# A change to a kernel

A Trainium2 kernel in Tile. Each change is traced through the code before it is run; then its result is given, and at the end why.

## The inputs

From the reference program:

~~~python
kernel_name = 'mk_seq_postln_d2_jaxref_r8_69c835'
~~~

The reference program's inputs, by name, type and shape:

~~~text
L0_attn_x: float32 [8, 256, 256]
L0_attn_W_Q: float32 [16, 128, 256]
L0_attn_W_K: float32 [16, 128, 256]
L0_attn_W_V: float32 [16, 128, 256]
L0_attn_W_O: float32 [16, 256, 128]
L0_ffn_gate_w: float32 [256, 32]
L0_ffn_wg: float32 [32, 256, 96]
L0_ffn_wu: float32 [32, 256, 96]
L0_ffn_wd: float32 [32, 96, 256]
L0_ffn_sg: float32 [256, 192]
L0_ffn_su: float32 [256, 192]
L0_ffn_sd: float32 [192, 256]
L1_attn_in_proj_w: float32 [1160, 256]
L1_attn_conv_w: float32 [640, 4]
L1_attn_conv_b: float32 [640]
L1_attn_dt_bias: float32 [8]
L1_attn_A_log: float32 [8]
L1_attn_D: float32 [8]
L1_attn_norm_w: float32 [512]
L1_attn_out_proj_w: float32 [256, 512]
L1_ffn_gate_w: float32 [16, 256]
L1_ffn_expert_up_w: float32 [16, 352, 256]
L1_ffn_expert_down_w: float32 [16, 256, 176]
L1_ffn_shared_up_w: float32 [704, 256]
L1_ffn_shared_down_w: float32 [256, 352]
~~~

## The kernel

This version passes the check below. Parts that the changes do not touch are left out, as marked.

~~~python
# ... lines 1 to 5 stand in the diff
from concourse import mybir
from concourse.masks import make_identity
from concourse._compat import with_exitstack
F32 = mybir.dt.float32
I32 = mybir.dt.int32
AF = mybir.ActivationFunctionType
ALU = mybir.AluOpType
AX = mybir.AxisListType
PSUM = bass.MemoryType.PSUM
P = 128
DM = 256
KC = DM // P
NB, SEQ = 8, 256
GT = 4
GN = GT * P
NG = NB * SEQ // GN
LN_EPS = 1e-5
NH = 16
QH = 4
NTOK = NB * SEQ
# ... lines 26 to 29 left out
class Moe:
    def __init__(self, name, n, f, top, halves):
        self.name, self.n, self.f, self.top = name, n, f, top
        self.halves, self.fh = halves, f // halves
        self.all = n + 2
        self.tiles = (NTOK * top - n) // P + n
        self.rows = n * NTOK + (self.tiles - NTOK * top // P) * P
        self.sure = -(-((NG - 1) * GN * top - n * (P - 1)) // P)
        self.per, self.dper = KC * 2 * f, halves * DM
NOWHERE = 1 << 20
ROW = DM + 2
M0 = Moe("m0", E0, F0, TOP0, 1)
M1 = Moe("m1", E1, F1, TOP1, 2)
ED = 512
HS, PD, ND = 8, 64, 64
PROJ = 2 * ED + 2 * ND + HS
RMS_EPS = 1e-6
CONV0, NORM0, DRES0, DTB0, ALOG0, NPAR = 0, 30, 34, 38, 46, 54
@with_exitstack
def kernel_body(
    ctx: ExitStack,
    tc: tile.TileContext,
    x_in: bass.AP,
    w_heads: bass.AP,
    w_v: bass.AP,
    gate0: bass.AP,
    w_gu0: bass.AP,
    w_dn0: bass.AP,
    w_in: bass.AP,
    w_out: bass.AP,
    params: bass.AP,
    gate1: bass.AP,
    w_gu1: bass.AP,
    w_dn1: bass.AP,
    out: bass.AP,
):
    nc = tc.nc
    const = ctx.enter_context(tc.tile_pool(name="const", bufs=1))
    xpool = ctx.enter_context(tc.tile_pool(name="x", bufs=1))
    small = ctx.enter_context(tc.tile_pool(name="small", bufs=3))
    psum = ctx.enter_context(tc.tile_pool(name="psum", bufs=2, space=PSUM))
    dram = ctx.enter_context(
        tc.tile_pool(name="dram", bufs=1, space=bass.MemoryType.DRAM)
    )
    BANKS = {"a": 3, "b": 2, "c": 2, "d": 1}
    def bank(tag, name):
        return psum.tile([P, 512], F32, name=name, tag=tag, bufs=BANKS[tag])
    x_rows = x_in.rearrange("b s d -> (b s) d")
    out_rows = out.rearrange("b s d -> (b s) d")
    def group_view(rows, g):
        return rows[g * GN : (g + 1) * GN, :].rearrange("(t p) d -> p t d", p=P)
    xg = []
    for g in range(NG):
        xt = xpool.tile([P, GT, DM], F32, name=f"x{g}", tag=f"x{g}")
        xg.append(xt)
    nc.sync.dma_start(xg[0], group_view(x_rows, 0))
    ident = const.tile([P, P], F32, name="ident", tag="ident")
    make_identity(nc, ident)
    cmask = const.tile([P, 3 * P], F32, name="cmask", tag="cmask")
    nc.gpsimd.memset(cmask, 0.0)
    tri = const.tile([P, 3 * P], F32, name="tri", tag="tri")
    nc.gpsimd.memset(tri, 1.0)
    for c in (0, 2):
        cols = slice(c * P, (c + 1) * P)
        nc.gpsimd.affine_select(
            out=cmask[:, cols], in_=cmask[:, cols], compare_op=ALU.is_ge,
            fill=-1e9, base=0, pattern=[[-1, P]], channel_multiplier=1,
        )
        nc.gpsimd.affine_select(
            out=tri[:, cols], in_=tri[:, cols], compare_op=ALU.is_ge,
            fill=0.0, base=0, pattern=[[1, P]], channel_multiplier=-1,
        )
    low = const.tile([P, 2 * P], F32, name="low", tag="low")
    nc.gpsimd.memset(low, 1.0)
    nc.gpsimd.affine_select(
        out=low[:, P:], in_=low[:, P:], compare_op=ALU.is_gt,
        fill=0.0, base=0, pattern=[[-1, P]], channel_multiplier=1,
    )
    ones = const.tile([P, P], F32, name="ones", tag="ones")
    nc.gpsimd.memset(ones, 1.0)
    root = const.tile([P, GT], F32, name="root", tag="root")
# ... lines 111 to 122 left out
    for m in (M0, M1):
        d = disp[m.name] = {}
        new = lambda shape, name, dt=F32: const.tile(
            shape, dt, name=f"{m.name}{name}", tag=f"{m.name}{name}"
# ... lines 127 to 148 left out
    def blank_buckets(m, blank):
        flat = disp[m.name]["xs"].rearrange("r d -> (r d)")
        many = blank.shape[1]
        total, step = m.rows * ROW, P * 60 * ROW
        for at in range(0, total, step):
# ... lines 154 to 165 left out
    w_gate1 = load_gate(gate1, E1, "w_gate1")
    def transposed_x(g, xtpool):
        xT = xtpool.tile([P, KC, GN], F32, name=f"xT{g}", tag="xT")
        for k in range(KC):
            ps = bank("a", f"xTp{g}_{k}")
            for t in range(GT):
                nc.tensor.transpose(
                    ps[:, t * P : (t + 1) * P], xg[g][:, t, k * P : (k + 1) * P], ident
                )
            nc.any.tensor_copy(xT[:, k, :], ps)
        return xT
    def layernorm(g, t):
        x = xg[g][:, t, :]
        st = small.tile([P, 6], F32, name="st", tag="st")
        nc.vector.bn_stats(st, x)
        mv = small.tile([P, 2], F32, name="mv", tag="mv")
        nc.vector.bn_aggr(mv, st)
        rstd = small.tile([P, 1], F32, name="rstd", tag="rstd")
        nc.vector.tensor_scalar_add(rstd, mv[:, 1:2], LN_EPS)
        nc.gpsimd.tensor_tensor(rstd, rstd, root[:, :1], ALU.pow)
        nc.vector.tensor_scalar(x, x, mv[:, 0:1], rstd, ALU.subtract, ALU.mult)
    SYNC, NOSYNC = (
# ... lines 188 to 190 left out
    def unordered(ins, key, done):
# ... lines 192 to 195 left out
        if len(done) > 1:
            tc.add_manual_dep(ins.ins, done[0].ins.name, NOSYNC, reason="behind the first")
        done.append(ins)
    def after_all(ins, first, done):
        if first is None:
            for w in done:
                tc.add_manual_dep(ins.ins, w.ins.name, SYNC, reason="reads what was written")
            return ins
        tc.add_manual_dep(ins.ins, first.ins.name, NOSYNC, reason="behind the first")
        return first
    def route(m, g, wgate, combine):
        d, n, top = disp[m.name], m.n, m.top
        xT = turned.tile([P, KC, GN], F32, name=f"{m.name}xT{g}", tag=f"xT{g}")
# ... lines 209 to 228 left out
        before = small.tile([P, GT, n], F32, name="before", tag="before", bufs=1)
# ... lines 230 to 245 left out
        wide = [P, top, GT, n]
# ... lines 247 to 257 left out
        each = small.tile(wide, F32, name="each", tag="each", bufs=1)
# ... lines 259 to 261 left out
        rows = small.tile([P, top, GT], I32, name=f"{m.name}rows", tag="rows", bufs=2)
# ... lines 263 to 268 left out
        for t in range(GT):
# ... lines 270 to 279 left out
            for k in range(top):
                ins = nc.gpsimd.indirect_dma_start(
# ... lines 282 to 288 left out
    def sure_tiles(m):
        d, n = disp[m.name], m.n
        d["before_last"] = len(d["scatters"])
        wide = [P, n, NTOK // P]
        cnt = bank("a", f"{m.name}cnt0")[:, :n]
        nc.tensor.matmul(cnt, lhsT=ones, rhs=d["run"], start=True, stop=True)
        over = small.tile(wide, F32, name="over", tag="each", bufs=1)
        nc.vector.tensor_tensor(
            over, cnt.unsqueeze(2).broadcast_to(wide),
            steps[:, 1:].unsqueeze(1).broadcast_to(wide), ALU.is_ge,
        )
        nt = small.tile([P, n], F32, name="nt", tag="nt", bufs=1)
        nc.vector.tensor_reduce(nt, over, AX.X, ALU.add)
        yield
        upto = small.tile([P, n], F32, name="upto", tag="upto", bufs=1)
        nc.vector.tensor_tensor_scan(upto, ones[:, :n], nt, 0.0, ALU.mult, ALU.add)
        done = small.tile([P, n], F32, name=f"{m.name}done", tag="done", bufs=1)
        d["done"] = done
        prev = small.tile([P, n], F32, name="prev", tag="prev", bufs=1)
        nc.vector.tensor_sub(prev, upto, nt)
        nc.vector.tensor_scalar_min(prev, prev, float(m.sure))
        nc.vector.tensor_scalar_min(done, upto, float(m.sure))
        nc.vector.tensor_sub(done, done, prev)
        yield from tile_table(m, 0, nt, upto, None)
    def other_tiles(m):
        d, n = disp[m.name], m.n
        wide = [P, n, NTOK // P]
# ... lines 316 to 335 left out
        off = small.tile([P, 1], F32, name="off", tag="off", bufs=1)
        nc.vector.tensor_reduce(off, cur, AX.X, ALU.add)
        yield from tile_table(m, 1, nt, upto, off)
    def tile_table(m, which, nt, upto, off):
# ... lines 340 to 342 left out
        col = small.tile([P, 4], F32, name="col", tag="col", bufs=1)
# ... lines 344 to 356 left out
        ps = bank("a", f"{m.name}tab{which}")
# ... lines 358 to 370 left out
    def load_weights(m, gu, dn, pool, lo, hi, parts, name):
        w = pool.tile([P, (hi - lo) * (m.per + m.dper)], F32, name=name, tag="w")
        at = (hi - lo) * m.per
# ... lines 374 to 383 left out
    class Experts:
        def __init__(self, m, sb):
            self.m, self.sb = m, sb
        def turned(self, x, name):
# ... lines 388 to 392 left out
            xT = self.sb.tile([P, KC, P], F32, name=f"{name}xT", tag="xT")
# ... lines 394 to 429 left out
        def shared(self, g, w, between=None):
# ... lines 431 to 434 left out
            for s in range(len(todo) + 2):
                if s < len(todo):
                    t, i = todo[s]
                    xT = disp[self.m.name]["xT"][g][:, :, t * P : (t + 1) * P]
# ... lines 439 to 442 left out
                if s >= 2 and s % 2 == 1:
                    t = todo[s - 2][0]
                    parts = [(hT.pop(s - 3), slice(0, 1)), (hT.pop(s - 2), slice(1, 2))]
# ... lines 446 to 450 left out
        def routed(self, w):
            m, d = self.m, disp[self.m.name]
            wgu, wdn = w
            rows, experts, xl, xT, h, hT = {}, {}, {}, {}, {}, {}
            first = {}
            why = "the table's entries are bounded by how it is made"
            MANY = 32
            def load(c, i, engine, top):
                which, at, end = (0, i, m.sure) if i < m.sure else (1, i - m.sure, m.tiles - m.sure)
                end = min(end, at + MANY)
                _, got = nc.values_load_multi_w_load_instructions(
# ... lines 462 to 464 left out
                return dict(zip(range(i, i + end - at), got))
            AHEAD = 8
            for s in range(-AHEAD, m.tiles + 2):
                i = s + AHEAD
                if i < m.tiles:
                    if i == m.sure:
                        while extras:
                            extra()
                    if i not in rows:
                        rows.update(load(1, i, mybir.EngineType.SP, m.rows - P))
                    xl[i] = self.sb.tile([P, ROW], F32, name=f"{m.name}xl{i}", tag="xl", bufs=14)
                    ins = nc.sync.dma_start(xl[i], d["xs"][bass.ds(rows[i], P), :])
                    part = i < m.sure
                    sent = d["scatters"][: d["before_last"]] if part else d["scatters"]
                    if part:
                        tc.declare_no_dep(
                            ins.ins, group=f"{m.name}xs", reason="rows of other tokens",
                            keep=[] if part in first else [w.ins for w in sent],
                        )
                    first[part] = after_all(ins, first.get(part), sent)
                i = s + 3
                if 0 <= i < m.tiles:
                    xT[i] = self.turned(xl[i], f"{m.name}{i}")
                i = s + 2
                if 0 <= i < m.tiles:
                    if i not in experts:
                        experts.update(load(0, i, mybir.EngineType.PE, m.n - 1))
                    h[i] = self.hidden(xT.pop(i), wgu, bass.ds(experts[i], 1), f"{m.name}{i}")
                i = s
                if 0 <= i < m.tiles:
                    hT[i] = self.turned_hidden(h.pop(i), f"{m.name}{i}")
                i = s - 2
                if 0 <= i < m.tiles:
                    y = self.down([(hT.pop(i), bass.ds(experts[i], 1))], wdn, f"{m.name}{i}")
                    row = xl.pop(i)
                    ys = self.sb.tile([P, DM], F32, name=f"{m.name}ys{i}", tag="ys", bufs=4)
                    nc.scalar.activation(ys, y, AF.Copy, scale=row[:, DM + 1 :])
                    ins = nc.gpsimd.indirect_dma_start(
                        out=d["ys"],
                        out_offset=bass.IndirectOffsetOnAxis(
                            ap=row[:, DM : DM + 1].bitcast(I32), axis=0
                        ),
                        in_=ys, in_offset=None, bounds_check=NTOK * m.top - 1, oob_is_err=False,
                    )
                    unordered(ins, f"{m.name}ys", d["results"])
                extra()
    def results(m, g, t):
        d, i = disp[m.name], g * GT + t
        gy = rowpool.tile([P, m.top, DM], F32, name=f"{m.name}gy{g}_{t}", tag="r")
        ins = nc.sync.dma_start(
            gy,
            d["ys"][i * P * m.top : (i + 1) * P * m.top, :].rearrange(
                "(p k) d -> p k d", k=m.top
            ),
# ... lines 519 to 529 stand in the diff
        for t in range(GT):
            best = small.tile([P, 8], F32, name="best", tag="best")
            nc.vector.max(best, scores[:, t, :n_exp])
            nc.vector.memset(best[:, top:], -1.0)
            nc.vector.match_replace(rest[:, t, :], best, scores[:, t, :], -2.0)
            if t % 2 == 1:
                yield
        mask = small.tile([P, GT, n_exp], F32, name="mask", tag="mask", bufs=1)
        nc.vector.tensor_single_scalar(mask, rest[:, :, :n_exp], -2.0, ALU.is_equal)
        cw = small.tile([P, GT, n_exp], F32, name="cw", tag="cw", bufs=1)
        nc.vector.tensor_mul(cw, scores[:, :, :n_exp], mask)
        tot = small.tile([P, GT], F32, name="tot", tag="tot")
        nc.vector.tensor_reduce(tot, cw, AX.X, ALU.add)
        nc.vector.tensor_scalar_add(tot, tot, 1e-20)
        nc.vector.reciprocal(tot, tot)
        nc.vector.tensor_mul(cw, cw, tot.unsqueeze(2).broadcast_to([P, GT, n_exp]))
        return cw, mask
    def combine0(lg):
        sc = small.tile([P, GT, E0 + 8 - TOP0], F32, name="sc0", tag="sc", bufs=1)
# ... lines 549 to 551 left out
        nc.scalar.activation(s, s, AF.Exp, scale=-1.0)
        yield
        nc.vector.tensor_scalar_add(s, s, 1.0)
        nc.vector.reciprocal(s, s)
        yield
        return (yield from top_weights(sc, E0, TOP0))
    def combine1(lg):
        wide = [P, GT, E1]
        mx = small.tile([P, GT], F32, name="mx", tag="mx")
        nc.vector.tensor_reduce(mx, lg, AX.X, ALU.max)
        ex = small.tile(wide, F32, name="ex", tag="ex", bufs=1)
        nc.vector.tensor_sub(ex, lg, mx.unsqueeze(2).broadcast_to(wide))
        nc.scalar.activation(ex, ex, AF.Exp)
        yield
        den = small.tile([P, GT], F32, name="den", tag="den")
        nc.vector.tensor_reduce(den, ex, AX.X, ALU.add)
        nc.vector.reciprocal(den, den)
        nc.vector.tensor_mul(ex, ex, den.unsqueeze(2).broadcast_to(wide))
        per = E1 // NGRP1
        gs = small.tile([P, GT, NGRP1 + 8 - TOPG1], F32, name="gs", tag="gs", bufs=1)
        nc.vector.memset(gs[:, :, NGRP1:], -1.0)
        nc.vector.tensor_reduce(
            gs[:, :, :NGRP1], ex.rearrange("p t (g e) -> p t g e", e=per), AX.X, ALU.max
        )
        gm = small.tile([P, GT, NGRP1 + 8 - TOPG1], F32, name="gm", tag="gm", bufs=1)
        for t in range(GT):
# ... lines 578 to 580 left out
            nc.vector.match_replace(gm[:, t, :], best, gs[:, t, :], 2.0)
        yield
        nc.vector.tensor_single_scalar(gm, gm, 1.5, ALU.is_gt)
        sc = small.tile([P, GT, E1 + 8 - TOP1], F32, name="sc1", tag="sc", bufs=1)
# ... lines 585 to 593 left out
    extras = []
    def extra():
        while extras:
            try:
                next(extras[0])
                return
            except StopIteration:
                extras.pop(0)
    SCALE = 1.0 / math.sqrt(P)
    w_head = {}
    turned = ctx.enter_context(tc.tile_pool(name="turned", bufs=1))
    rowpool = ctx.enter_context(tc.tile_pool(name="rows", bufs=4))
    wshared = ctx.enter_context(tc.tile_pool(name="wshared", bufs=1))
    with ExitStack() as st:
        xtpool = st.enter_context(tc.tile_pool(name="xT", bufs=2))
# ... lines 609 to 615 left out
        for q in range(NH // QH):
            at = NH * 6 * P + q * KC * QH * P
# ... lines 618 to 644 left out
        def project_qk(g, h, xT):
            got = []
            for i in range(2):
                ps = bank("a", f"qkp{g}_{h}_{i}")
                for k in range(KC):
                    at = (2 * i + k) * P
# ... lines 651 to 661 left out
        def probabilities(g, h, b, qT, kT):
            c0 = b * SEQ
# ... lines 664 to 674 left out
            total = small.tile([P, 2], F32, name=f"total{g}_{h}_{b}", tag="total")
            pr = pp.tile([P, 3 * P], F32, name=f"pr{g}_{h}_{b}", tag="pr", bufs=5)
            for i, cols in enumerate((slice(0, P), slice(P, 3 * P))):
                nc.vector.tensor_tensor_reduce(
                    out=neg[:, cols], in0=sc[:, cols], in1=cmask[:, cols],
                    scale=-SCALE, scalar=3.0e38, op0=ALU.add, op1=ALU.min,
                    accum_out=least[:, i : i + 1],
                )
                nc.scalar.activation(
                    pr[:, cols], neg[:, cols], AF.Exp, bias=least[:, i : i + 1],
                    scale=-1.0, accum_out=total[:, i : i + 1],
# ... lines 686 to 690 left out
        def attend(g, h, b, pr, vs, zps):
# ... lines 692 to 698 left out
            cols = slice((h % QH) * P, (h % QH + 1) * P)
# ... lines 700 to 720 left out
        for g in range(NG):
            xT = transposed_x(g, xtpool)
            waiting, zs, zps = [], [], None
            def second_half():
                nonlocal zs, zps
                h, b, pr, vs = waiting.pop(0)
# ... lines 727 to 729 left out
                if b == 1:
                    z = zp.tile([P, GN], F32, name=f"z{g}_{h}", tag="z")
                    nc.scalar.copy(z, zps)
                    zs.append(z)
# ... lines 734 to 736 left out
            for h in range(NH):
                if h % QH == 0:
                    vs = project_v(g, h // QH, xT)
                qT, kT = project_qk(g, h, xT)
                for b in range(2):
                    waiting.append((h, b, probabilities(g, h, b, qT, kT), vs))
                    if len(waiting) > LAG:
                        second_half()
                    extra()
            while waiting:
                second_half()
            extras.append(route(M0, g, w_gate0, combine0))
            if g == NG - 2:
                extras.append(sure_tiles(M0))
        extras.append(other_tiles(M0))
    sw = ctx.enter_context(tc.tile_pool(name="ssmw", bufs=1))
    par = sw.tile([P, NPAR], F32, name="par", tag="par")
    win = sw.tile([P, KC, PROJ], F32, name="win", tag="win")
    wout = sw.tile([P, ED // P, DM], F32, name="wout", tag="wout")
    a_neg = sw.tile([P, HS], F32, name="a_neg", tag="a_neg")
    def load_mixer():
        nc.sync.dma_start(par, params)
        nc.sync.dma_start(win, w_in)
        nc.sync.dma_start(wout, w_out)
    def mixer_weights():
        for j in range(ED // P):
            nc.vector.tensor_scalar_mul(
                wout[:, j, :], wout[:, j, :], par[:, NORM0 + j : NORM0 + j + 1]
            )
        nc.scalar.activation(a_neg, par[:, ALOG0 : ALOG0 + HS], AF.Exp)
        nc.vector.tensor_scalar_mul(a_neg, a_neg, -1.0)
    def mixture(m, gu, dn, wsh, early, late):
        with ExitStack() as st:
            sb = st.enter_context(tc.tile_pool(name=f"{m.name}sb", bufs=4))
            wpool = st.enter_context(tc.tile_pool(name=f"{m.name}w", bufs=1))
# ... lines 772 to 774 left out
                ex.shared(g, wsh)
            if m is M0:
                load_mixer()
            ex.routed(w)
            late(ex)
    first = {}
    def after0(ex):
        for g in range(NG - 1, NG):
            ex.shared(g, wsh0)
        mixer_weights()
        for t in range(3):
# ... lines 786 to 818 stand in the diff
                for k in range(KC):
                    nc.tensor.matmul(
                        ps[:, t * HS : (t + 1) * HS], lhsT=xT[:, k, t * P : (t + 1) * P],
# ... lines 822 to 828 stand in the diff
                par[:, DTB0 : DTB0 + HS].unsqueeze(1).broadcast_to(shape),
# ... lines 830 to 836 stand in the diff
            nc.vector.tensor_mul(z, z, u)
            z2 = new("dtz2")
            nc.vector.tensor_mul(z2, z, z)
            s = new("dts")
            nc.vector.tensor_scalar_mul(s, z2, 1.0 / 17.0)
            for k in (15, 13, 11, 9, 7, 5, 3):
                nc.vector.scalar_tensor_tensor(s, s, 1.0 / k, z2, ALU.add, ALU.mult)
            nc.vector.scalar_tensor_tensor(s, s, 1.0, z, ALU.add, ALU.mult)
            dt = new("dt")
            nc.vector.tensor_scalar_max(dt, v, 0.0)
            nc.vector.scalar_tensor_tensor(dt, s, 2.0, dt, ALU.mult, ALU.add)
# ... lines 848 to 1017 stand in the diff
        ahead = [results(M1, *at) for at in tiles[:3]]
        todo = iter(range(len(tiles)))
        def finish(n):
            for i in range(n):
                i = next(todo)
                g, t = tiles[i]
                combined(M1, g, t, ahead.pop(0))
                nc.sync.dma_start(out_rows[i * P : (i + 1) * P, :], xg[g][:, t, :])
                if i + 3 < len(tiles):
                    ahead.append(results(M1, *tiles[i + 3]))
        ex.shared(NG - 2, wsh1, lambda: finish(2))
        ex.shared(NG - 1, wsh1, lambda: finish(1))
        finish(GT)
    mixture(M1, w_gu1, w_dn1, wsh1, NG - 2, after1)
def _rows(w):
    return w.reshape(KC, P, w.shape[1]).transpose(1, 0, 2)
def _experts(wg, wu, wd, halves):
    n, _, f = wg.shape
    gu = np.concatenate([wg, wu], axis=2).reshape(n, KC, P, 2 * f).transpose(2, 0, 1, 3)
    dn = wd.reshape(n, halves, f // halves, DM).transpose(2, 0, 1, 3)
    return gu.reshape(P, -1), dn.reshape(f // halves, -1)
def _layouts(i):
    i = {k: np.asarray(v) for k, v in i.items()}
    heads = np.concatenate(
        [
            i["L0_attn_W_Q"].reshape(NH, P, KC, P).transpose(0, 3, 2, 1).reshape(NH, P, DM),
            i["L0_attn_W_K"].reshape(NH, P, KC, P).transpose(0, 3, 2, 1).reshape(NH, P, DM),
# ... lines 1045 to 1048 left out
    w_v = (
        i["L0_attn_W_V"].reshape(NH // QH, QH, P, KC, P).transpose(0, 4, 3, 1, 2)
        .reshape(NH // QH, P, KC, QH * P)
    )
    split = lambda w: w.reshape(DM, 2, -1).transpose(1, 0, 2)
    both = lambda a, b: np.concatenate([a, b], axis=0)
    gu0, dn0 = _experts(
        both(i["L0_ffn_wg"], split(i["L0_ffn_sg"])),
        both(i["L0_ffn_wu"], split(i["L0_ffn_su"])),
        both(i["L0_ffn_wd"], i["L0_ffn_sd"].reshape(2, F0, DM)), M0.halves,
    )
    up, down = i["L1_ffn_expert_up_w"].transpose(0, 2, 1), i["L1_ffn_expert_down_w"]
    sup, sdown = i["L1_ffn_shared_up_w"].T, i["L1_ffn_shared_down_w"]
    gu1, dn1 = _experts(
        both(up[:, :, :F1], split(sup[:, :SH1])), both(up[:, :, F1:], split(sup[:, SH1:])),
        both(down.transpose(0, 2, 1), sdown.T.reshape(2, F1, DM)), M1.halves,
    )
    conv = np.concatenate([i["L1_attn_conv_w"], i["L1_attn_conv_b"][:, None]], axis=1)
    params = np.zeros((P, NPAR), conv.dtype)
    for c in range(4):
        params[:, CONV0 + 5 * c : CONV0 + 5 * c + 5] = conv[c * P : (c + 1) * P]
    for c in range(2):
        at = CONV0 + 5 * (4 + c)
        params[:ND, at : at + 5] = conv[ED + c * ND : ED + (c + 1) * ND]
    params[:, NORM0 : NORM0 + 4] = i["L1_attn_norm_w"].reshape(4, P).T
    params[:, DRES0 : DRES0 + 4] = np.repeat(i["L1_attn_D"], PD).reshape(4, P).T
    params[:, DTB0 : DTB0 + HS] = i["L1_attn_dt_bias"][None, :]
    params[:, ALOG0 : ALOG0 + HS] = i["L1_attn_A_log"][None, :]
    return {
        "x": i["L0_attn_x"],
        "w_heads": heads,
        "w_v": w_v,
        "gate0": _rows(i["L0_ffn_gate_w"]),
        "w_gu0": gu0,
        "w_dn0": dn0,
        "w_in": _rows(i["L1_attn_in_proj_w"].T),
        "w_out": i["L1_attn_out_proj_w"].T.reshape(ED // P, P, DM).transpose(1, 0, 2),
        "params": params,
        "gate1": _rows(i["L1_ffn_gate_w"].T),
# ... lines 1088 to 1090 left out
def kernel(**inputs):
    import concourse.bacc as bacc
    from concourse.bass_utils import run_bass_kernel_spmd
    nc = bacc.Bacc("TRN2", target_bir_lowering=False, num_devices=1)
    arrays, args = {}, []
    for name, a in _layouts(inputs).items():
        a = np.ascontiguousarray(a)
        arrays[f"in_{name}"] = a
        args.append(
            nc.dram_tensor(
                f"in_{name}", a.shape, mybir.dt.from_np(a.dtype), kind="ExternalInput"
            ).ap()
        )
    args.append(nc.dram_tensor("out", (NB, SEQ, DM), F32, kind="ExternalOutput").ap())
# ... lines 1105 to 1107 left out
    return r.results[0]["out"]
~~~

## The check

Each version is built for the chip and then run in the instruction-level simulator with its race detector on. The run must end, and the outputs must be finite and agree with the reference within bounds. A version can fail by a data race, a semaphore race, a deadlock, NaN or inf, wrong values, a read of memory that it has not written, or a refusal by the build. The simulator fills memory that was never written with NaN and refuses most reads of bytes that still belong to an earlier tile. Tile gives a tile its slot at its first write; tiles of one tag take their slots in the order in which the code first writes them, while other ready work may be reordered; a deadlock over slots is found when the kernel is built. The race detector takes semaphore waits and drains, with what follows from them, as order. Queue order serves between TensorE's matmuls and transposes, except in the row-tile case below; on another engine it does not order a compute instruction's write after an earlier compute instruction's read, whatever the distance. It also counts as data races, when nothing orders them, two engines on one PSUM bank and 32-partition quadrant, reads included; two matmuls from different row tiles of one tiling mode into one bank and quadrant; and two Pool instructions in which different Q7 cores both read or both write the same 16 partitions, the cores being counted from each operand's start partition. A wait on an engine's compute instruction covers its earlier compute instructions. Most reads of SBUF or PSUM bytes last written under another tensor's name are refused, padding included.

## Change 1, to the kernel above

~~~diff
--- before.py
+++ after.py
@@ -1,5 +1,6 @@
 import math
 from contextlib import ExitStack
+from fractions import Fraction
 import numpy as np
 import concourse.bass as bass
 import concourse.tile as tile
@@ -519,11 +520,26 @@
         )
         d["first"] = after_all(ins, d["first"], d["results"])
         return gy
+    def normed(g, t):
+        x = xg[g][:, t, :]
+        st = small.tile([P, 6], F32, name="st", tag="st")
+        nc.vector.bn_stats(st, x)
+        mv = small.tile([P, 2], F32, name="mv", tag="mv")
+        nc.vector.bn_aggr(mv, st)
+        rstd = small.tile([P, 1], F32, name="rstd", tag="rstd")
+        nc.vector.tensor_scalar_add(rstd, mv[:, 1:2], LN_EPS)
+        nc.gpsimd.tensor_tensor(rstd, rstd, root[:, :1], ALU.pow)
+        off = small.tile([P, 1], F32, name="off", tag="lnoff")
+        nc.vector.scalar_tensor_tensor(off, mv[:, 0:1], -1.0, rstd, ALU.mult, ALU.mult)
+        nc.scalar.activation(x, x, AF.Identity, bias=off, scale=rstd)
     def combined(m, g, t, gy):
-        total = small.tile([P, DM], F32, name=f"{m.name}sum{g}_{t}", tag="each", bufs=1)
-        nc.vector.tensor_reduce(total, gy.rearrange("p k d -> p d k"), AX.X, ALU.add)
-        nc.vector.tensor_add(xg[g][:, t, :], xg[g][:, t, :], total)
-        layernorm(g, t)
+        half = m.top // 2
+        x = xg[g][:, t, :]
+        nc.vector.tensor_add(gy[:, :half, :], gy[:, :half, :], gy[:, half:, :])
+        nc.vector.tensor_add(x, x, gy[:, 0, :])
+        for k in range(1, half):
+            nc.vector.tensor_add(x, x, gy[:, k, :])
+        normed(g, t)
     def top_weights(scores, n_exp, top):
         width = n_exp + 8 - top
         rest = small.tile([P, GT, width], F32, name="rest", tag="rest", bufs=1)
@@ -786,33 +802,55 @@
             first[t] = results(M0, 0, t)
     mixture(M0, w_gu0, w_dn0, wsh0, NG - 1, after0)
     wsh1 = load_weights(M1, w_gu1, w_dn1, wshared, E1, E1 + 2, 1, "m1ws")
+    def weave(*parts):
+        live = [[Fraction(1, n), Fraction(1, n), gen] for n, gen in parts]
+        while live:
+            first = min(live, key=lambda p: p[0])
+            try:
+                next(first[2])
+                first[0] += first[1]
+                yield
+            except StopIteration:
+                live.remove(first)
     with ExitStack() as st:
         xtpool = st.enter_context(tc.tile_pool(name="xT1", bufs=2))
         act = st.enter_context(tc.tile_pool(name="ssma", bufs=1))
-        wk = st.enter_context(tc.tile_pool(name="ssmk", bufs=3))
-        def project(xT, col, n, name):
-            ps = bank("a", name)
+        wk = st.enter_context(tc.tile_pool(name="ssmk", bufs=2))
+        HB = 4
+        FRONT, BACK, COMBINE, ROUTE = 24, 38, 8, 22
+        dres = act.tile([P, ED // P, P], F32, name="dres", tag="dres")
+        for j in range(ED // P):
+            nc.vector.tensor_scalar_mul(
+                dres[:, j, :], ident, par[:, DRES0 + j : DRES0 + j + 1]
+            )
+        exps, silus = [], []
+        def curve(out, src, func, after, kept, **kw):
+            ins = nc.scalar.activation(out, src, func, **kw)
+            if after:
+                tc.add_manual_dep(
+                    ins.ins, after[-1].ins.name, NOSYNC, reason="one table after the other"
+                )
+            kept.append(ins)
+        def tap(n, i, k):
+            at = CONV0 + 5 * i + k
+            return par[:n, at : at + 1]
+        def convolved(g, xT, i):
+            ps = bank("a", f"cv{g}_{i}")
             for k in range(KC):
                 nc.tensor.matmul(
-                    ps[:n, :], lhsT=win[:, k, col : col + n], rhs=xT[:, k, :],
+                    ps, lhsT=win[:, k, ED + i * P : ED + (i + 1) * P], rhs=xT[:, k, :],
                     start=(k == 0), stop=(k == KC - 1),
                 )
-            return ps
-        def convolved(g, xT, i, n, dst):
-            ps = project(xT, ED + i * P if i < 5 else ED + 4 * P + ND, n, f"cv{g}_{i}")
-            pad = wk.tile([P, 2, SEQ + 3], F32, name=f"pad{g}_{i}", tag="pad", bufs=2)
-            nc.gpsimd.memset(pad[:n, :, 0:3], 0.0)
-            nc.scalar.copy(pad[:n, :, 3:], ps[:n, :].rearrange("p (b s) -> p b s", b=2))
-            cv = wk.tile([P, 2, SEQ], F32, name=f"conv{g}_{i}", tag="conv", bufs=2)
-            tap = lambda k: par[:n, CONV0 + 5 * i + k : CONV0 + 5 * i + k + 1]
-            nc.vector.tensor_scalar(
-                cv[:n], pad[:n, :, 0:SEQ], tap(0), tap(4), ALU.mult, ALU.add
-            )
-            for k in range(1, 4):
+            cv = wk.tile([P, 2, SEQ], F32, name=f"conv{g}_{i}", tag="conv")
+            v = ps.rearrange("p (b s) -> p b s", b=2)
+            nc.scalar.activation(cv, v, AF.Identity, bias=tap(P, i, 4), scale=tap(P, i, 3))
+            for k in (2, 1, 0):
+                late = 3 - k
                 nc.vector.scalar_tensor_tensor(
-                    cv[:n], pad[:n, :, k : k + SEQ], tap(k), cv[:n], ALU.mult, ALU.add
-                )
-            nc.scalar.activation(dst, cv[:n].rearrange("p b s -> p (b s)"), AF.Silu)
+                    cv[:, :, late:], v[:, :, : SEQ - late], tap(P, i, k), cv[:, :, late:],
+                    ALU.mult, ALU.add,
+                )
+            return cv.rearrange("p b s -> p (b s)")
         def time_steps(g, xT):
             ps = bank("a", f"dtp{g}")
             for t in range(GT):
@@ -822,7 +860,7 @@
                         rhs=win[:, k, PROJ - HS :], start=(k == 0), stop=(k == KC - 1),
                     )
             shape = [P, GT, HS]
-            new = lambda name: wk.tile(shape, F32, name=f"{name}{g}", tag=name, bufs=2)
+            new = lambda name: wk.tile(shape, F32, name=f"{name}{g}", tag=name)
             v = new("dtv")
             nc.vector.tensor_add(
                 v, ps[:, : GT * HS].rearrange("p (t h) -> p t h", h=HS),
@@ -830,7 +868,8 @@
             )
             u = new("dtu")
             nc.vector.scalar_tensor_tensor(u, v, -1.0, v, ALU.mult, ALU.max)
-            nc.scalar.activation(u, u, AF.Exp, scale=-1.0)
+            curve(u, u, AF.Exp, silus, exps, scale=-1.0)
+            yield
             z = new("dtz")
             nc.vector.tensor_scalar_add(z, u, 2.0)
             nc.vector.reciprocal(z, z)
@@ -848,170 +887,239 @@
             a = new("dta")
             nc.vector.tensor_mul(a, dt, a_neg.unsqueeze(1).broadcast_to(shape))
             return dt, a
-        def group(g):
-            xT = transposed_x(g, xtpool)
-            dt, a = time_steps(g, xT)
-            B = act.tile([ND, GN], F32, name=f"B{g}", tag="B", bufs=2)
-            C = act.tile([ND, GN], F32, name=f"C{g}", tag="C", bufs=2)
-            convolved(g, xT, 4, ND, B)
-            extra()
-            convolved(g, xT, 5, ND, C)
-            extra()
-            gms = []
+        got = {}
+        def front(g):
+            f = got[g] = {}
+            xT = xtpool.tile([P, KC, GN], F32, name=f"xT{g}", tag="xT")
+            for k in range(KC):
+                ps = bank("a", f"xTp{g}_{k}")
+                for t in range(GT):
+                    nc.tensor.transpose(
+                        ps[:, t * P : (t + 1) * P], xg[g][:, t, k * P : (k + 1) * P], ident
+                    )
+                nc.scalar.copy(xT[:, k, :], ps)
+                yield
+            dt, a = yield from time_steps(g, xT)
+            f["dt"] = dt
+            yield
+            ps = bank("a", f"edge{g}")[:, : GT * HS]
+            for t in range(GT):
+                nc.tensor.matmul(
+                    ps[:, t * HS : (t + 1) * HS],
+                    lhsT=tri[:, :P] if t % 2 else low[:, P:], rhs=a[:, t, :],
+                    start=True, stop=True,
+                )
+            edge = wk.tile([P, GT, HS], F32, name=f"edge{g}", tag="edge")
+            curve(edge.rearrange("p t h -> p (t h)"), ps, AF.Exp, silus, exps)
+            f["edge"] = edge
+            ddt = wk.tile([P, 2, HS], F32, name=f"ddt{g}", tag="ddt")
+            both = lambda x: x.rearrange("p (b t) h -> p b t h", t=2)[:, :, 0, :]
+            nc.vector.tensor_mul(ddt, both(dt), both(edge))
+            f["ddt"] = ddt
+            yield
+            f["e"] = {}
+            for t in range(GT):
+                for q in range(HS // HB):
+                    r = wk.tile([P, HB, P], F32, name=f"r{g}_{t}_{q}", tag="r")
+                    for i in range(HB):
+                        h = q * HB + i
+                        nc.scalar.activation(
+                            r[:, i, :], tri[:, :P], AF.Copy, scale=a[:, t, h : h + 1]
+                        )
+                    sg = bank("b", f"sg{g}_{t}_{q}")
+                    nc.tensor.matmul(
+                        sg, lhsT=low[:, P:], rhs=r.rearrange("p h s -> p (h s)"),
+                        start=True, stop=True,
+                    )
+                    e = act.tile([P, HB, P], F32, name=f"e{g}_{t}_{q}", tag="e", bufs=12)
+                    curve(e.rearrange("p h s -> p (h s)"), sg, AF.Exp, silus, exps)
+                    f["e"][t, q] = e
+                    yield
+            cv = convolved(g, xT, 4)
+            BC = []
+            for i in range(2):
+                x = act.tile([ND, GN], F32, name=f"{'BC'[i]}{g}", tag="BC"[i], bufs=1 + i)
+                curve(x, cv[i * ND : (i + 1) * ND, :], AF.Silu, exps, silus)
+                BC.append(x)
+            B, C = BC
+            f["C"] = C
+            yield
+            f["h"] = []
+            for j in range(ED // P):
+                cv = convolved(g, xT, j)
+                h = act.tile([P, GN], F32, name=f"h{g}_{j}", tag="h", bufs=8)
+                curve(h, cv, AF.Silu, exps, silus)
+                f["h"].append(h)
+                yield
+            ps = bank("a", f"gmp{g}")
+            for t in range(GT):
+                cols = slice(t * P, (t + 1) * P)
+                nc.tensor.matmul(
+                    ps[:, cols], lhsT=B[:, cols], rhs=C[:, cols], start=True, stop=True
+                )
+            gm = act.tile([P, GT, P], F32, name=f"gm{g}", tag="gm", bufs=2)
+            nc.vector.tensor_mul(
+                gm, ps.rearrange("p (t s) -> p t s", t=GT),
+                tri[:, :P].unsqueeze(1).broadcast_to([P, GT, P]),
+            )
+            f["gm"] = gm
+            yield
+            ps = bank("a", f"Bp{g}")
             for b in range(2):
-                c0 = b * SEQ
-                ps = bank("a", f"gmp{g}_{b}")
-                nc.tensor.matmul(
-                    ps[:, : 2 * P], lhsT=B[:, c0 : c0 + P], rhs=C[:, c0 : c0 + SEQ],
-                    start=True, stop=True,
-                )
-                nc.tensor.matmul(
-                    ps[:, 2 * P : 3 * P], lhsT=B[:, c0 + P : c0 + SEQ],
-                    rhs=C[:, c0 + P : c0 + SEQ], start=True, stop=True,
-                )
-                gm = act.tile([P, 3 * P], F32, name=f"gm{g}_{b}", tag=f"gmat{b}", bufs=2)
-                nc.vector.tensor_mul(gm, tri, ps[:, : 3 * P])
-                gms.append(gm)
-            hs, gates = [], []
-            for j in range(ED // P):
-                h = act.tile([P, GN], F32, name=f"h{g}_{j}", tag=f"h{j}", bufs=2)
-                convolved(g, xT, j, P, h)
-                extra()
-                hs.append(h)
-            for j in range(ED // P):
-                gt = act.tile([P, GN], F32, name=f"gt{g}_{j}", tag=f"gt{j}", bufs=2)
-                nc.scalar.activation(gt, project(xT, j * P, P, f"gtp{g}_{j}"), AF.Silu)
-                gates.append(gt)
-                extra()
-            hdt = []
+                nc.tensor.transpose(
+                    ps[:, b * ND : (b + 1) * ND], B[:, 2 * b * P : (2 * b + 1) * P],
+                    ident[:ND, :ND],
+                )
+            Bt = act.tile([P, 2, ND], F32, name=f"Bt{g}", tag="Bt", bufs=2)
+            nc.scalar.copy(Bt.rearrange("p b n -> p (b n)"), ps[:, : 2 * ND])
+            f["Bt"] = Bt
+            yield
+            f["gate"] = []
             for t in range(GT):
-                ps = bank("a", f"hdp{g}_{t}")
-                for j in range(ED // P):
-                    nc.tensor.transpose(
-                        ps[:, j * P : (j + 1) * P], hs[j][:, t * P : (t + 1) * P], ident
+                ps = bank("a", f"gtp{g}_{t}")
+                for k in range(KC):
+                    nc.tensor.matmul(
+                        ps, lhsT=xT[:, k, t * P : (t + 1) * P], rhs=win[:, k, :ED],
+                        start=(k == 0), stop=(k == KC - 1),
                     )
-                hd = act.tile([P, HS, PD], F32, name=f"hd{g}_{t}", tag=f"hd{t}")
-                nc.vector.tensor_mul(
-                    hd, ps.rearrange("p (h d) -> p h d", d=PD),
-                    dt[:, t, :].unsqueeze(2).broadcast_to([P, HS, PD]),
-                )
-                hdt.append(hd)
-            def decayed(i, b):
-                t0 = 2 * b
-                r0 = wk.tile([P, P], F32, name=f"r0_{g}_{i}_{b}", tag="r0")
-                nc.vector.tensor_scalar_mul(r0, low[:, P:], a[:, t0, i : i + 1])
-                r1 = wk.tile([P, 2 * P], F32, name=f"r1_{g}_{i}_{b}", tag="r1")
-                nc.vector.tensor_scalar_mul(r1, low, a[:, t0 + 1, i : i + 1])
-                sg = bank("b", f"sg{g}_{i}_{b}")[:, : 3 * P]
-                nc.tensor.matmul(
-                    sg[:, : 2 * P], lhsT=r0, rhs=tri[:, : 2 * P], start=True, stop=False
-                )
-                nc.tensor.matmul(
-                    sg[:, P : 2 * P], lhsT=r1[:, :P], rhs=tri[:, :P], start=False, stop=True
-                )
-                nc.tensor.matmul(
-                    sg[:, 2 * P :], lhsT=r1[:, P:], rhs=tri[:, :P], start=True, stop=True
-                )
-                m = wk.tile([P, 3 * P], F32, name=f"m{g}_{i}_{b}", tag="m")
-                nc.scalar.activation(m, sg, AF.Exp)
-                nc.vector.tensor_mul(m, m, gms[b])
-                return m
-            yps = {}
-            def mixed(i, b, m):
-                j, at = divmod(i, 2)
-                if at == 0 and b == 0:
-                    yps[j] = bank("c", f"y{g}_{j}")
-                rows = slice(at * PD, (at + 1) * PD)
-                c0 = b * SEQ
-                nc.tensor.matmul(
-                    yps[j][rows, c0 : c0 + SEQ], lhsT=hdt[2 * b][:, i, :],
-                    rhs=m[:, : 2 * P], start=True, stop=False,
-                )
-                nc.tensor.matmul(
-                    yps[j][rows, c0 + P : c0 + SEQ], lhsT=hdt[2 * b + 1][:, i, :],
-                    rhs=m[:, 2 * P :], start=False, stop=True,
-                )
-                if at == 1 and b == 1:
+                gt = act.tile([P, ED], F32, name=f"gt{g}_{t}", tag="gt", bufs=8)
+                curve(gt, ps, AF.Silu, exps, silus)
+                f["gate"].append(gt)
+                yield
+        def back(g):
+            f = got.pop(g)
+            ms, hds, states, yfs, yfTs, rmss = {}, {}, {}, {}, {}, {}
+            for s in range(GT + 3):
+                t = s
+                if t < GT:
+                    ps = bank("b", f"hdp{g}_{t}")
+                    for j in range(ED // P):
+                        nc.tensor.transpose(
+                            ps[:, j * P : (j + 1) * P], f["h"][j][:, t * P : (t + 1) * P], ident
+                        )
+                    v = ps.rearrange("p (h d) -> p h d", d=PD)
+                    wide = [P, HS, PD]
+                    hd = act.tile(wide, F32, name=f"hd{g}_{t}", tag="hd", bufs=3)
+                    nc.vector.tensor_mul(hd, v, f["dt"][:, t, :].unsqueeze(2).broadcast_to(wide))
+                    hds[t] = hd
+                    if t % 2 == 0:
+                        hx = act.tile(wide, F32, name=f"hx{g}_{t}", tag="hx")
+                        nc.vector.tensor_mul(
+                            hx, v, f["ddt"][:, t // 2, :].unsqueeze(2).broadcast_to(wide)
+                        )
+                    yield
+                    for q in range(HS // HB):
+                        m = f["e"][t, q]
+                        nc.vector.tensor_mul(
+                            m, m, f["gm"][:, t : t + 1, :].broadcast_to([P, HB, P])
+                        )
+                        ms[t, q] = m
+                        yield
+                    if t % 2 == 0:
+                        ps = bank("d", f"Sp{g}_{t}")[:ND, :]
+                        nc.tensor.matmul(
+                            ps, lhsT=f["Bt"][:, t // 2, :], rhs=hx.rearrange("p h d -> p (h d)"),
+                            start=True, stop=True,
+                        )
+                        S = act.tile([ND, ED], F32, name=f"S{g}_{t}", tag="S")
+                        nc.scalar.copy(S, ps)
+                        states[t] = S
+                        yield
+                t = s - 1
+                if 0 <= t < GT:
+                    y = bank("c", f"y{g}_{t}")
+                    for j in range(ED // P):
+                        nc.tensor.matmul(
+                            y[:, j * P : (j + 1) * P], lhsT=f["h"][j][:, t * P : (t + 1) * P],
+                            rhs=dres[:, j, :], start=True, stop=False,
+                        )
+                    yield
+                    hd = hds.pop(t)
+                    for q in range(HS // HB):
+                        m = ms.pop((t, q))
+                        for i in range(HB):
+                            h = q * HB + i
+                            nc.tensor.matmul(
+                                y[:, h * PD : (h + 1) * PD], lhsT=m[:, i, :], rhs=hd[:, h, :],
+                                start=False, stop=True,
+                            )
+                        yield
+                    yf = act.tile([P, ED], F32, name=f"yf{g}_{t}", tag="yf", bufs=2)
+                    if t % 2:
+                        ps = bank("d", f"yo{g}_{t}")
+                        nc.tensor.matmul(
+                            ps, lhsT=f["C"][:, t * P : (t + 1) * P], rhs=states.pop(t - 1),
+                            start=True, stop=True,
+                        )
+                        nc.vector.tensor_mul(
+                            yf.rearrange("p (h d) -> p h d", d=PD),
+                            ps.rearrange("p (h d) -> p h d", d=PD),
+                            f["edge"][:, t, :].unsqueeze(2).broadcast_to([P, HS, PD]),
+                        )
+                        nc.vector.tensor_add(yf, yf, y)
+                        yield
+                        nc.vector.tensor_mul(yf, yf, f["gate"][t])
+                    else:
+                        nc.vector.tensor_mul(yf, y, f["gate"][t])
+                    yfs[t] = yf
+                    sq = wk.tile([P, ED], F32, name=f"sq{g}_{t}", tag="sq", bufs=1)
+                    rms = small.tile([P, 1], F32, name=f"rms{g}_{t}", tag="rms")
+                    nc.scalar.activation(sq, yf, AF.Square, accum_out=rms)
+                    nc.vector.tensor_scalar(rms, rms, 1.0 / ED, RMS_EPS, ALU.mult, ALU.add)
+                    nc.gpsimd.tensor_tensor(rms, rms, root[:, :1], ALU.pow)
+                    rmss[t] = rms
+                    yield
+                t = s - 2
+                if 0 <= t < GT:
+                    ps = bank("b", f"yfp{g}_{t}")
+                    yf = yfs.pop(t)
+                    for j in range(ED // P):
+                        cols = slice(j * P, (j + 1) * P)
+                        nc.tensor.transpose(ps[:, cols], yf[:, cols], ident)
+                    yfT = act.tile([P, ED // P, P], F32, name=f"yfT{g}_{t}", tag="yfT", bufs=2)
+                    nc.scalar.copy(yfT.rearrange("p j n -> p (j n)"), ps)
+                    yfTs[t] = yfT
+                    yield
+                t = s - 3
+                if 0 <= t < GT:
+                    yfT = yfTs.pop(t)
+                    ps = bank("b", f"out{g}_{t}")[:, :DM]
+                    for j in range(ED // P):
+                        nc.tensor.matmul(
+                            ps, lhsT=yfT[:, j, :], rhs=wout[:, j, :],
+                            start=(j == 0), stop=(j == ED // P - 1),
+                        )
                     nc.vector.scalar_tensor_tensor(
-                        hs[j], hs[j], par[:, DRES0 + j : DRES0 + j + 1], yps[j],
-                        ALU.mult, ALU.add,
+                        xg[g][:, t, :], ps, rmss.pop(t), xg[g][:, t, :], ALU.mult, ALU.add
                     )
-                    nc.vector.tensor_mul(hs[j], hs[j], gates[j])
-                    nc.scalar.activation(gates[j], hs[j], AF.Square)
-            waiting = []
-            for i in range(HS):
-                for b in range(2):
-                    waiting.append((i, b, decayed(i, b)))
-                    if len(waiting) > 2:
-                        mixed(*waiting.pop(0))
-                    extra()
-            while waiting:
-                mixed(*waiting.pop(0))
-            ps = bank("d", f"ssq{g}")
-            for t in range(GT):
-                for j in range(ED // P):
-                    nc.tensor.matmul(
-                        ps[:, t : t + 1], lhsT=gates[j][:, t * P : (t + 1) * P], rhs=ones[:, 0:1],
-                        start=(j == 0), stop=(j == ED // P - 1),
-                    )
-            rms = small.tile([P, GT], F32, name="rms", tag="rms")
-            nc.vector.tensor_scalar(
-                rms, ps[:, :GT], 1.0 / ED, RMS_EPS, ALU.mult, ALU.add
-            )
-            nc.gpsimd.tensor_tensor(rms, rms, root, ALU.pow)
-            for t in range(GT):
-                ps = bank("a", f"yo{g}_{t}")
-                for j in range(ED // P):
-                    nc.tensor.matmul(
-                        ps[:, :DM], lhsT=hs[j][:, t * P : (t + 1) * P], rhs=wout[:, j, :],
-                        start=(j == 0), stop=(j == ED // P - 1),
-                    )
-                nc.vector.scalar_tensor_tensor(
-                    xg[g][:, t, :], ps[:, :DM], rms[:, t : t + 1], xg[g][:, t, :],
-                    ALU.mult, ALU.add,
-                )
-                layernorm(g, t)
-        waits = {}
-        def fetch(g, t):
-            waits[g, t] = results(M0, g, t)
-        def combine(g, t):
-            combined(M0, g, t, waits.pop((g, t)))
-        for t in range(3):
-            waits[0, t] = first[t]
+                    normed(g, t)
+                    yield
+        waits = dict(((0, t), gy) for t, gy in first.items())
         def all_combined(g):
             for t in range(GT):
-                if (g, t) not in waits:
-                    fetch(g, t)
-                if t < GT - 1 and (g, t + 1) not in waits:
-                    fetch(g, t + 1)
+                for i in (t, t + 1):
+                    if i < GT and (g, i) not in waits:
+                        waits[g, i] = results(M0, g, i)
                 yield
-                combine(g, t)
+                combined(M0, g, t, waits.pop((g, t)))
                 yield
-        for _ in all_combined(0):
-            pass
-        pending = []
+        def take(*parts):
+            for _ in weave(*parts):
+                pass
+        take((COMBINE, all_combined(0)))
+        take((FRONT, front(0)), (COMBINE, all_combined(1)))
         for g in range(NG):
-            both = pending + ([all_combined(g + 1)] if g + 1 < NG else [])
-            pending = []
-            def turns(both=both):
-                while both:
-                    for x in list(both):
-                        try:
-                            next(x)
-                            yield
-                        except StopIteration:
-                            both.remove(x)
-            extras.append(turns())
-            group(g)
-            while extras:
-                extra()
-            pending.append(route(M1, g, w_gate1, combine1))
-            if g == NG - 2:
-                def and_table(r=pending.pop()):
-                    yield from r
-                    yield from sure_tiles(M1)
-                pending.append(and_table())
-        extras.extend(pending)
+            parts = [(BACK, back(g))]
+            if g + 1 < NG:
+                parts.append((FRONT, front(g + 1)))
+            if g + 2 < NG:
+                parts.append((COMBINE, all_combined(g + 2)))
+            if g > 0:
+                parts.append((ROUTE, route(M1, g - 1, w_gate1, combine1)))
+            take(*parts)
+            if g == NG - 1:
+                extras.append(sure_tiles(M1))
+        extras.append(route(M1, NG - 1, w_gate1, combine1))
         extras.append(other_tiles(M1))
     def after1(ex):
         tiles = [(g, t) for g in range(NG) for t in range(GT)]
~~~

### Trace

1. Hunks in order.
- Imports: `Fraction` is added.
- `normed`, `combined`: a new [P,1] `off` (tag "lnoff"); the sum over k becomes adds in place in `gy`, then into `xg`.
- `weave`: pure Python interleaving of generators.
- SSM pools: `wk` drops to 2 bufs, `act` stays at 1; new `dres`, `curve`, `tap`; `convolved` reads PSUM bank "a" directly.
- `time_steps`: the Exp goes through `curve`, and a yield is added.
- `group` is replaced by `front` and `back`, with tags edge, ddt, r, e, B, C, h, gm, Bt, gt, hd, hx, S, yf, sq, yfT and banks a, b, c, d.
- Driver: `take` replaces the extras loop for layer 1.

2. `normed`. `off = mv[:,0]*-1*rstd`, then Identity with `scale=rstd, bias=off` gives (x-mean)*rstd. `rstd` is made on Pool from SBUF operands, and `root` is the same exponent as before. All operands are in SBUF. The algebra matches `layernorm`.

3. `combined`. With `half = m.top // 2`, columns half to top are added to the lower ones, then slots 0 to half-1 go into x. This covers every slot if `top` is even. The constants TOP0 and TOP1 are in left-out lines; if `top` were odd, the shapes `[:half]` and `[half:]` would differ. No printed line settles it, so nothing is rested on it.

4. `convolved`. Old form: pad by three zeros, tap k reads s+k-3. New form: tap 3 at shift 0 through the activation with bias tap 4, then k=2,1,0 with `late`=1,2,3 adding `v[:,:,:SEQ-late]` to `cv[:,:,late:]`. Tap k still reads s-(3-k), separately per batch. For i=4 the 128 columns are B then C, and `tap(P,4,k)` needs C's taps on partitions 64-127. `_layouts` puts `params[:ND, at:at+5]` for c=0 at i=4 and c=1 at i=5, so partitions 64-127 of i=4 stay zero unless the layout changed.

5. Is that layout touched? The diff ends inside `kernel_body`, and the printed `_layouts` still reads `at = CONV0 + 5 * (4 + c)` with `params[:ND, ...]`. So in the changed kernel C's taps and bias are zeros, C = Silu(0) = 0, and the state terms vanish: finite, wrong numbers. This is a value fault, to be ranked later.

6. The accumulation in bank "c". For t=0, `y` is [128,512] fp32, one whole bank. Four matmuls run with `start=True, stop=False` at columns 0-127, 128-255, 256-383 and 384-511. The Trainium skill's PSUM page says a starting matmul clears the written bits of the entire 2 KiB bank on the quadrants written, leaving data. After j=3 only columns 384-511 have bits set. Heads follow with `start=False`: h=0 at columns 0-63 finds clear bits and overwrites. Heads 0 to 5 therefore lose the `dres` term, and only heads 6 and 7 add. In code order this gives a second fault.

7. Slots of tag "e": 12 for 8 per group. Front(g+1)'s fifth tile needs group g's first released. In the weave that fifth tile is front's step 10 of 24 (0.42), while back(g) reads (t=0,q=0) at its step 9, weighed by `BACK` = 38 (0.24). The eighth tile is step 13 (0.54) and needs (t=1,q=1), read at back's step 18 (0.47). The releases precede the claims.

8. Other front-to-back tags. h holds 8 for 4 per group, gt 8 for 4, C, gm and Bt 2 each. B has 1, and its readers (`gmp`, `Bp`) stand in the same front, before the next group's B. In back, hd has 3, with at most two or three alive: hd_t is made at s=t and used at s=t+1. hx has 1: hx_0 is read by Sp_0 at s=0, and hx_2 is written at s=2. These close.

9. Tag "S". The pool line is `act = ... tile_pool(name="ssma", bufs=1)`, and `S = act.tile([ND, ED], F32, ..., tag="S")` passes no `bufs`, so one slot. Bank "d" is `BANKS = {... "d": 1}`, also one slot. Run the loop for g=0.
- s=0, t=0: Sp_0 is written in bank d; `nc.scalar.copy(S, ps)` fills S_0; bank d is freed after the copy.
- s=1, first block t=1: odd, no state. Second block t=0: even, no `yo`. S_0 is still unread.
- s=2, first block t=2: `ps = bank("d", "Sp0_2")`, a matmul into it, then the copy into S_2. Second block t=1: `ps = bank("d", "yo0_1")`, a matmul with `rhs=states.pop(0)`, which is S_0.

10. Can these be scheduled in any order? S_2's first write needs the only S slot, which S_0 holds until its last reader, the `yo0_1` matmul. That matmul is the first write of tile `yo0_1`, which needs the only slot of bank d. Tiles of tag d are first written in code order, so `Sp0_2` goes before `yo0_1`. `Sp0_2` is free to start, since hx_2 and Bt are ready and Sp_0 has been copied out. It then holds bank d until its reader, the copy into S_2, has run. So copy S_2 waits for S_0's release, which waits for `yo0_1`, which waits for bank d, which waits for copy S_2.

11. Could reordering break the ring? Other ready work may move, but `yo0_1` cannot pass `Sp0_2` within tag d. Would a release occur sooner? A tile's release depends on all its accessors, and S_0's includes the `yo0_1` matmul at s=2. The dict `states` keeping both tiles changes nothing about slots. The ring has no free edge, and it arises in group 0, the first `back`.

12. Remaining places, briefly. `curve` adds NOSYNC edges only on Act, from earlier-traced instructions, so they follow code order. `ddt` uses `both(edge)` at t=0 and t=2, matching the `Bt` blocks. Pool reads no PSUM: `rms` and `rstd` are in SBUF. The `low[:, P:]` times tri form of `sg` is well shaped, [P,512] in one bank.

13. Weighing. Steps 5 and 6 describe faults that would show only in a run. Step 10 is a slot cycle on every allowed order, found when the kernel is built, and so met first. The forecast is a deadlock over the single S slot and the single d bank.

Verdict before the run: it deadlocks (chance of passing: 2 in 100).

### Result

The version deadlocked.

~~~text
DeadlockException: Deadlock detected!
Tile gs_11277 (needed by I-11278, InstMemset from kernel.py::588) is waiting for a slot of tag 'gs' (without tag= or offset=, a tile's tag is its name) of pool 'small' (bufs=1); all of that tag's slots are held by gs_10598.
Tile sc1_11313 (needed by I-11314, InstMemset from kernel.py::601) is waiting for a slot of tag 'sc' of pool 'small' (bufs=1); all of that tag's slots are held by sc1_10634.
Tile y0_3_10367 (needed by I-10368, InstMatmult from kernel.py::1032) is waiting for a slot of tag 'c' of pool 'psum' (bufs=2); all of that tag's slots are held by y0_1_10168, y0_2_10273.
Tile S0_2_10157 (needed by I-10158, InstTensorCopy from kernel.py::1025) is waiting for a slot of tag 'S' of pool 'ssma' (bufs=1); all of that tag's slots are held by S0_0_10013.
Tile yo0_1_10191 (needed by I-10192, InstMatmult from kernel.py::1050) is waiting for a slot of tag 'd' of pool 'psum' (bufs=1); all of that tag's slots are held by Sp0_2_10155.
If the tiles on a line above must be live at the same time, raise bufs= for their tag or give some of them another tag.
  line 1213, in kernel: with tile.TileContext(nc) as tc:
~~~

## Why change 1 failed

Another version passed the same check. Against the failing version (the hunks that bear on the fault; 3 others are left out):

~~~diff
--- before.py
+++ after.py
@@ -926,7 +926,7 @@
                         nc.scalar.activation(
                             r[:, i, :], tri[:, :P], AF.Copy, scale=a[:, t, h : h + 1]
                         )
-                    sg = bank("b", f"sg{g}_{t}_{q}")
+                    sg = bank("a", f"sg{g}_{t}_{q}")
                     nc.tensor.matmul(
                         sg, lhsT=low[:, P:], rhs=r.rearrange("p h s -> p (h s)"),
                         start=True, stop=True,
@@ -1016,7 +1016,7 @@
                         ms[t, q] = m
                         yield
                     if t % 2 == 0:
-                        ps = bank("d", f"Sp{g}_{t}")[:ND, :]
+                        ps = bank("b", f"Sp{g}_{t}")[:ND, :]
                         nc.tensor.matmul(
                             ps, lhsT=f["Bt"][:, t // 2, :], rhs=hx.rearrange("p h d -> p (h d)"),
                             start=True, stop=True,
~~~

The message reports a ring between two single-slot tags. `S = act.tile([ND, ED], F32, name=f"S{g}_{t}", tag="S")` takes the pool's `bufs=1`, and `BANKS` gives tag "d" one slot, shared by `Sp` and `yo`. In `back(0)` at s=2 the code writes `Sp0_2` before `yo0_1`, and tiles of one tag are first written in code order.

`Sp0_2` holds "d" until its copy into `S0_2` has run. `S0_2` waits for `S0_0`. `S0_0` is held until its last reader, the `yo0_1` matmul with `rhs=states.pop(t - 1)`. `yo0_1` waits for "d". The message prints this ring: `S0_2_10157` behind `S0_0_10013`, and `yo0_1_10191` behind `Sp0_2_10155`. The lines for `gs`, `sc1` and `y0_3` name other waiting tiles; likely they only wait behind the stall.

The repair writes `ps = bank("b", f"Sp{g}_{t}")[:ND, :]`, which leaves "d" to `yo`. `yo0_1` can then run and release `S0_0`, so the single S slot suffices. It is a cure. Moving `sg` to "a" is likely there to relieve "b", which now also carries `Sp`; that move alone was not run. The deciding rule comes from the slot rules stated with the check, and the message shows it.

On a chip. The build stops while the instructions are being ordered, so no program exists and nothing reaches a chip.

The trace in hindsight. The forecast was right, by the real cause: steps 9 to 11 trace the printed ring, tile by tile. 

Step 3 left open whether `top` is even, and no line printed here settles it. Step 5's fault, zero taps for C on partitions 64 to 127, is presumably absent from the passing version, since its values agree with the reference; the lines that would show it are not printed. The same holds for step 6's, four `start=True` matmuls clearing one bank. Neither fault was reached in the failing version. The slots counted in step 7 do not appear in the message.

To carry over. When a change gives a tile one slot and fills it from a one-slot PSUM tag that the tile's last reader also writes, run the loop to the second fill and check whether that fill is written before the reader frees the first.
